# A change to a kernel

A Trainium2 kernel in raw Bass. Each change is traced through the code before it is run; then its result is given, and at the end why.

## The inputs

From the reference program:

~~~python
kernel_name = 'mk_prb_d1_jaxref_r4_d9dd17'
~~~

The reference program's inputs, by name, type and shape:

~~~text
L0_attn_x: float32 [8, 1024, 256]
L0_attn_Wq: float32 [256, 256]
L0_attn_Wk: float32 [128, 256]
L0_attn_Wv: float32 [128, 256]
L0_attn_Wo: float32 [256, 256]
L0_attn_bo: float32 [256]
L0_ffn_weight_q: int8 [256, 256]
L0_ffn_weight_scale: float32 [256]
L0_ffn_bias: float32 [256]
~~~

## The kernel

This version passes the check below. Parts that the changes do not touch are left out, as marked.

~~~python
from contextlib import ExitStack
import numpy as np
import concourse.bass as bass
import concourse.mybir as mybir
from concourse.alu_op_type import AluOpType as ALU
F32 = mybir.dt.float32
BF16 = mybir.dt.bfloat16
I8 = mybir.dt.int8
I32 = mybir.dt.int32
ACT = mybir.ActivationFunctionType
AX_X = mybir.AxisListType.X
P = 128
BATCH, SEQ, EMBED = 8, 1024, 256
HEADS, KV_HEADS, HEAD_DIM = 16, 8, 16
GROUP = HEADS // KV_HEADS
TOKENS = BATCH * SEQ
TILES = TOKENS // P
UNITS = BATCH * KV_HEADS
BLOCKS = SEQ // P
HALF = SEQ // 2
EC = EMBED // P
PARTS = 3
QK_CHUNKS = 3
PAIRS = ((3, 0, 0, 0, 1), (2, 1, 0, 0, 1), (1, 2, 0, 0, 0))
SPLIT_ROWS = sum(p[0] for p in PAIRS) * HEAD_DIM
ALIBI_ROWS = 3 * BLOCKS
ROW_K = SPLIT_ROWS + ALIBI_ROWS
MAX_ROWS = 2
COL_K = ROW_K + MAX_ROWS
# ... lines 30 to 32 left out
Q_MAX = 127.0
# ... lines 34 to 39 stand in the diff
PBUFS = 4
SLOTS = 2 * BLOCKS
ROW_SET = 3 + 1 + GROUP * 3 + 1
COL_SET = ROW_SET + GROUP * MAX_ROWS
def alibi_rows():
    tok = np.arange(SEQ)
    block, inside = tok // P, tok % P
# ... lines 47 to 53 stand in the diff
    dist = -abs(np.arange(P)[:, None] - np.arange(P)[None, :]).astype(np.float64)
# ... lines 55 to 57 left out
def build(nc, x, wqk_t, wv_t, wo_t, w8_t, w_scale, bias_attn, bias_lin, q_alibi, k_alibi, diag,
          eye, parts_dram, out):
    ctx = ExitStack()
    with ctx:
        def sb(name, shape, dt=F32):
            return ctx.enter_context(nc.sbuf_tensor(name, shape, dt))
        def sem(name):
            return ctx.enter_context(nc.semaphore(name))
        wqk = sb("wqk", [P, EC, QK_CHUNKS * P])
        wv = sb("wv", [P, EC, P])
        wo = sb("wo", [P, EC, EMBED])
        w8_words = sb("w8_words", [P, EC, EMBED // 4], I32)
        w8 = sb("w8", [P, EC, EMBED], BF16)
        wscale = sb("wscale", [P, EMBED])
        bias = sb("bias", [P, EMBED])
        bias2 = sb("bias2", [P, EMBED])
        eye_f = sb("eye_f", [P, P])
        eye_b = sb("eye_b", [P, P], BF16)
        half_pow = sb("half_pow", [P, 1])
        base = sb("base", [P, RING, EMBED])
# ... lines 78 to 80 left out
        xn = sb("xn", [P, 2, EMBED])
# ... lines 82 to 95 stand in the diff
        d_row = sb("d_row", [P, 2, GROUP * P], BF16)
        k_col = sb("k_col", [P, 2, SEQ], BF16)
        q_col = sb("q_col", [P, 2, GROUP, SEQ], BF16)
# ... lines 99 to 101 left out
        neg_max = sb("neg_max", [P, 2, MAX_ROWS * BLOCKS], BF16)
        neg_max_t = sb("neg_max_t", [MAX_ROWS * BLOCKS, 2, P], BF16)
        probs = sb("probs", [P, PBUFS, GROUP, SEQ])
# ... lines 105 to 121 stand in the diff
        xn_ready = sem("xn_ready")
        xscale_ready = sem("xscale_ready")
        xq_ready = sem("xq_ready")
        xn_turned = sem("xn_turned")
        xn_t_ready = sem("xn_t_ready")
        qkv_made = sem("qkv_made")
# ... lines 128 to 134 stand in the diff
        lin_made = sem("lin_made")
        lin_scaled = sem("lin_scaled")
        base_ready = sem("base_ready")
# ... lines 138 to 140 left out
        row_scores = sem("row_scores")
# ... lines 142 to 144 left out
        max_t_ready = sem("max_t_ready")
# ... lines 146 to 151 left out
        att_normed = sem("att_normed")
        att_tile_ready = sem("att_tile_ready")
        att_turned = sem("att_turned")
        att_t_ready = sem("att_t_ready")
# ... lines 156 to 162 stand in the diff
            eng.wait_ge(s, value)
        def wait_apart(eng, s, value):
            if isinstance(value, int) and value <= 0:
                return
            if not isinstance(value, int):
                eng.wait_ge(consts_loaded, CONSTS)
            eng.wait_ge(s, value)
# ... lines 170 to 178 left out
        def run_units(eng, unit):
            for first, end, prep, prev, proj, row_heads, row_set in SEGMENTS:
                flags = dict(prep=prep, prev=prev, proj=proj, row_heads=row_heads, row_set=row_set)
                if end - first == 1:
                    unit(first, first % 2, flags)
                else:
                    assert (end - first) % 2 == 0
# ... lines 186 to 202 stand in the diff
        @block.sync
        def _(sp):
            def load_x(t):
                sp.dma_start(base[:, bass.ds(t % RING, 1), :].rearrange("p a d -> p (a d)"),
# ... lines 207 to 213 stand in the diff
            def load_set(u, k_dst, q_dst, d_dst, k_rows, done):
                g, tok = u % KV_HEADS, (u // KV_HEADS) * SEQ
# ... lines 216 to 239 left out
            def place_max(u, par, e):
                wait_apart(sp, max_t_ready, GROUP * u + e + 1)
                for m in range(MAX_ROWS):
                    sp.dma_start(q_col[ROW_K + m:ROW_K + m + 1, par, e, :].rearrange(
# ... lines 244 to 306 stand in the diff
        def _(pool):
# ... lines 308 to 310 left out
            pool.wait_ge(consts_loaded, CONSTS)
# ... lines 312 to 314 left out
            def find_rstd(t, par):
                wait_apart(pool, stats_ready, 2 * (t + 1))
                wait_apart(pool, xn_ready, t - 1)
                pool.tensor_scalar(rstd[:, par, 0:1], mean_var[:, par, 1:2], LN_EPS, 1.0, ALU.add,
                                   ALU.mult).then_inc(rstd_ready, 1)
# ... lines 320 to 392 stand in the diff
                dve.bn_aggr(mean_var[:, par, :], stats[:, par, :]).then_inc(stats_ready, 1)
            def normalise(t, par):
                dve.wait_ge(stats_ready, 2 * t + 2)
                dve.wait_ge(rstd_ready, 2 * (t + 1))
                wait(dve, xq_ready, 3 * (t - 1))
                wait(dve, xn_turned, t - 1)
                dve.tensor_scalar(xn[:, par, :], x_at(t), mean_var[:, par, 0:1], rstd[:, par, 1:2],
                                  ALU.subtract, ALU.mult).then_inc(xn_ready, 1)
            def find_scale(t, par):
                dve.wait_ge(xn_ready, t + 1)
                wait(dve, lin_scaled, t - 1)
                dve.tensor_reduce(amax[:, par, :], xn[:, par, :], AX_X, ALU.max,
                                  apply_absolute_value=True).then_inc(xscale_ready, 1)
                dve.wait_ge(xscale_ready, 3 * t + 1)
                dve.tensor_scalar(xscale[:, par, :], amax[:, par, :], Q_EPS, 1.0 / Q_MAX, ALU.max,
# ... lines 408 to 424 stand in the diff
                    wait(dve, max_split, 2 * (n - 1))
                dve.tensor_reduce(row_max[:, e, qb:qb + 1], ps_row[qb % 2][:, :], AX_X,
                                  ALU.max).then_inc(row_max_found, 1)
            def split_max(n, e):
                dve.wait_ge(row_max_found, BLOCKS * (n + 1))
                wait(dve, max_turned, n - 1)
                dve.tensor_scalar(neg_max[:, e, 0:BLOCKS], row_max[:, e, :], -1.0, None,
                                  ALU.mult).then_inc(max_split, 1)
                dve.wait_ge(max_split, 2 * n + 1)
                dve.scalar_tensor_tensor(out=neg_max[:, e, BLOCKS:2 * BLOCKS], in0=row_max[:, e, :],
# ... lines 435 to 443 stand in the diff
                turned = ps_work[:, :].rearrange("p (s e h c) -> p e h s c", s=4, e=GROUP, h=2)
                dve.reciprocal(rsum[:, :, :],
                               ps_work[:, :].rearrange("p (s j c) -> p s j c", s=4, j=4)[
                                   :, :, :, HEAD_DIM:HEAD_DIM + 1].rearrange(
                                       "p s j c -> p s (j c)")).then_inc(rsum_ready, 1)
                dve.wait_ge(rsum_ready, u + 1)
                for e in range(GROUP):
                    dst = att[:, bass.ds(u // KV_HEADS % 2 * BLOCKS, BLOCKS),
                              bass.ds(u % KV_HEADS * GROUP * HEAD_DIM + e * HEAD_DIM, HEAD_DIM)]
                    sums = rsum[:, :, 2 * e:2 * e + 2].rearrange("p s h -> p h s").unsqueeze(3)
                    dve.tensor_tensor(dst.rearrange("p (h s) c -> p h s c", h=2),
# ... lines 455 to 466 stand in the diff
                for s in range(SLOTS):
                    if s < BLOCKS and f["row_heads"] >= 1:
                        reduce_block(GROUP * u + 3, 1, s)
# ... lines 470 to 533 stand in the diff
                    wait(act, pv_done, BLOCKS * u + c - PBUFS + 1)
                for h in range(2):
                    act.wait_ge(col_scores, 2 * SLOTS * u + 2 * s + h + 1)
                    act.activation(probs[:, c % PBUFS, e, h * HALF:(h + 1) * HALF], ps_col[h][:, :],
                                   ACT.Exp, scale=SCALE).then_inc(exp_done, 1)
            def keep_pv(u):
# ... lines 540 to 549 stand in the diff
                for s in range(SLOTS):
# ... lines 551 to 615 stand in the diff
                q = q_row[0:ROW_K, par, e, qb * P:(qb + 1) * P]
                for h in range(2):
                    here = ps_row[qb % 2][:, h * HALF:(h + 1) * HALF]
                    mm = pe.matmul(here, q, k_row[0:ROW_K, par, h * HALF:(h + 1) * HALF], start=True,
                                   stop=(h != diag_half))
                    if h == diag_half:
                        mm = pe.matmul(here[:, diag_at:diag_at + P], eye_b[:, :],
                                       d_row[:, par, e * P:(e + 1) * P], start=False, stop=True)
# ... lines 624 to 643 stand in the diff
                k = k_col[0:COL_K, par, c * P:(c + 1) * P]
                for h in range(2):
                    wait(pe, exp_done, 2 * SLOTS * u + 2 * s + h - 1)
# ... lines 647 to 652 left out
            def pv_block(u, par, c):
# ... lines 654 to 661 left out
                mm.then_inc(pv_done, 1)
            def turn_pv(u):
                pe.wait_ge(pv_copied, u + 1)
                for s in range(4):
# ... lines 666 to 685 stand in the diff
                    col_block(u, par, s)
                    if s < BLOCKS and f["row_heads"] >= 1:
                        row_block(GROUP * u + 3, 1 - par, 1, s)
                    if s >= BLOCKS and f["row_heads"] >= 2:
                        if s == BLOCKS:
                            wait_row_set(u + 2, par)
                        row_block(GROUP * u + 4, par, 0, s - BLOCKS)
                    if s == 1 and f["prev"]:
# ... lines 694 to 750 stand in the diff
# ... lines 751 to 771 left out
    parts_dram = nc.dram_tensor("parts_dram", (QK_CHUNKS * P, PARTS, TOKENS), BF16).ap()
# ... lines 773 to 776 left out
~~~

## The check

Each version is built for the chip and then run in the instruction-level simulator with its race detector on. The run must end, and the outputs must be finite and agree with the reference within bounds. A version can fail by a data race, a semaphore race, a deadlock, NaN or inf, wrong values, a read of memory that it has not written, or a refusal by the build. The simulator fills memory that was never written with NaN and refuses most reads of bytes that still belong to an earlier tile.

## Change 1, to the kernel above

~~~diff
--- before.py
+++ after.py
@@ -34,6 +34,8 @@
 ROUND = 12582912.0
 SCALE = HEAD_DIM ** -0.5
 PREP_AHEAD = 11
+FIRST_TILES = 9
+BULK_TILES = 10
 OUT_BEHIND = 9
 RING = 32
 ATT_RING = 16
@@ -47,7 +49,7 @@
     onehot = (block[None, :] == np.arange(BLOCKS)[:, None]).astype(np.float64)
     far = np.arange(BLOCKS)[:, None] - block[None, :]
     q = np.stack([2.0 ** -(1 + e) * np.concatenate([onehot, onehot, onehot * inside])
-                  for e in range(GROUP)])
+                  for e in range(GROUP)], 1)
     one = np.concatenate([-float(P) * abs(far), np.sign(far) * inside[None, :], -np.sign(far) * 1.0])
     k = np.stack([np.concatenate([4.0 ** -g * one, np.ones((MAX_ROWS, SEQ))])
                   for g in range(KV_HEADS)])
@@ -82,14 +84,14 @@
         amax = sb("amax", [P, 2, 1])
         xscale = sb("xscale", [P, 2, 1])
         xinv = sb("xinv", [P, 2, 1])
+        xclip = sb("xclip", [P, EMBED])
         xround = sb("xround", [P, EMBED])
-        xint = sb("xint", [P, EMBED])
         xq = sb("xq", [P, 2, EMBED], BF16)
         xn_t = sb("xn_t", [P, EC, P])
         xq_t = sb("xq_t", [P, EC, P], BF16)
-        rest = sb("rest", [P, QK_CHUNKS * P])
+        rest = sb("rest", [P, 2, QK_CHUNKS * P])
         parts = sb("parts", [P, 2, PARTS, QK_CHUNKS * P], BF16)
-        lin = sb("lin", [P, EMBED])
+        lin = sb("lin", [P, 2, EMBED])
         v_all = sb("v_all", [P, RING, P])
         k_row = sb("k_row", [P, 2, SEQ], BF16)
         q_row = sb("q_row", [P, 2, GROUP, SEQ], BF16)
@@ -105,17 +107,20 @@
         pv_out = sb("pv_out", [P, HALF])
         rsum = sb("rsum", [P, 4, 4])
         att = sb("att", [P, ATT_RING, EMBED])
-        att_tile = sb("att_tile", [P, EMBED])
-        att_t = sb("att_t", [P, EC, P])
+        att_tile = sb("att_tile", [P, 2, EMBED])
+        att_t = sb("att_t", [P, 2, EC, P])
         out_tile = sb("out_tile", [P, 2, EMBED])
         ps_row = [ctx.enter_context(nc.psum_tensor(f"ps_row{i}", [P, SEQ], F32)) for i in range(2)]
         ps_col = [ctx.enter_context(nc.psum_tensor(f"ps_col{i}", [P, HALF], F32)) for i in range(2)]
         ps_pv = ctx.enter_context(nc.psum_tensor("ps_pv", [P, HALF], F32))
         ps_work = ctx.enter_context(nc.psum_tensor("ps_work", [P, HALF], F32))
-        work_b = ps_work[:, :].bitcast(BF16)
+        early = [(ps_row[i][:, 0:HALF], ps_row[i][:, HALF:SEQ]) for i in range(2)]
+        work = (ps_work[:, :], ps_work[:, :])
         consts_loaded = sem("consts_loaded")
+        alibi_loaded = sem("alibi_loaded")
         consts_made = sem("consts_made")
         w8_ready = sem("w8_ready")
+        first_x_loaded = [sem(f"first_x_loaded{i}") for i in range(2)]
         x_loaded = sem("x_loaded")
         stats_ready = sem("stats_ready")
         rstd_ready = sem("rstd_ready")
@@ -128,7 +133,8 @@
         v_kept = sem("v_kept")
         high_ready = sem("high_ready")
         rest_ready = sem("rest_ready")
-        parts_ready = sem("parts_ready")
+        middle_ready = sem("middle_ready")
+        low_ready = sem("low_ready")
         parts_stored = sem("parts_stored")
         xq_turned = sem("xq_turned")
         xq_t_ready = sem("xq_t_ready")
@@ -156,7 +162,8 @@
         projected = sem("projected")
         out_ready = sem("out_ready")
         out_stored = [sem(f"out_stored{i}") for i in range(2)]
-        CONSTS = 16 * 16
+        CONSTS = 16 * 8
+        ALIBI = 16 * 2
         def wait(eng, s, value):
             if isinstance(value, int) and value <= 0:
                 return
@@ -186,17 +193,14 @@
                     with eng.Fori(first, end - 1, 2) as u0:
                         for j in range(2):
                             unit(u0 + j, (first + j) % 2, flags)
-        def prepare_first(eng, prepare):
-            prepare(0, 0)
-            with eng.Fori(1, PREP_AHEAD - 1, 2) as t0:
+        def staggered(eng, first, end, step):
+            step(first, None, first % 2)
+            step(first + 1, first, (first + 1) % 2)
+            with eng.Fori(first + 2, end - 2, 2) as t0:
                 for j in range(2):
-                    prepare(t0 + j, (1 + j) % 2)
-        def project_last(eng, project):
-            first = UNITS - OUT_BEHIND
-            with eng.Fori(first, TILES - 1, 2) as t0:
-                for j in range(2):
-                    project(t0 + j, (first + j) % 2)
-            project(TILES - 1, (TILES - 1) % 2)
+                    step(t0 + j, t0 + j - 1, (first + j) % 2)
+            step(end - 1, end - 2, (end - 1) % 2)
+            step(None, end - 1, end % 2)
         def bank_half(block):
             return block // (BLOCKS // 2), (block % (BLOCKS // 2)) * P
         block = ctx.enter_context(nc.Block())
@@ -207,7 +211,7 @@
                              x[bass.ds(t * P, P), :]).then_inc(x_loaded, 16)
             def store_parts(t, par):
                 wait_apart(sp, parts_stored, 16 * QK_CHUNKS * t)
-                wait_apart(sp, parts_ready, 2 * (t + 1))
+                wait_apart(sp, low_ready, t + 1)
                 for c in range(QK_CHUNKS):
                     sp.dma_start(parts_dram[c * P:(c + 1) * P, :, bass.ds(t * P, P)],
                                  parts[:, par, :, c * P:(c + 1) * P]).then_inc(parts_stored, 16)
@@ -244,63 +248,72 @@
                         "p (a r) -> p a r", a=BLOCKS),
                         neg_max_t[m * BLOCKS:(m + 1) * BLOCKS, e, :]).then_inc(
                             col_set_loaded[par], 16)
-            for dst, src in ((wqk, wqk_t), (wv, wv_t), (wo, wo_t), (w8_words, w8_t)):
+            sp.dma_start(base[:, 0, :], x[0:P, :]).then_inc(first_x_loaded[0], 16)
+            sp.dma_start(eye_f[:, :], eye).then_inc(consts_loaded, 16)
+            sp.dma_start(base[:, 1:BULK_TILES, :],
+                         x[P:BULK_TILES * P, :].rearrange("(t p) d -> p t d", p=P)).then_inc(
+                             first_x_loaded[1], 16)
+            for dst, src in ((wqk, wqk_t), (wv, wv_t), (w8_words, w8_t), (wo, wo_t)):
                 sp.dma_start(dst[:, :, :], src.rearrange("(c p) n -> p c n", p=P)).then_inc(
                     consts_loaded, 16)
             for dst, src in ((wscale, w_scale), (bias, bias_attn), (bias2, bias_lin)):
                 sp.dma_start(dst[:, :], src.unsqueeze(0).broadcast_to([P, EMBED])).then_inc(
                     consts_loaded, 16)
-            sp.dma_start(eye_f[:, :], eye).then_inc(consts_loaded, 16)
-            for s in range(2):
-                for e in range(GROUP):
-                    for dst in (q_row, q_col):
-                        sp.dma_start(dst[SPLIT_ROWS:ROW_K, s, e, :], q_alibi[e]).then_inc(
-                            consts_loaded, 16)
-            load_x(0)
-            def prepare(t, par):
-                wait_apart(sp, x_loaded, 16 * (t + 1))
-                load_x(t + 1)
-                store_parts(t, par)
-            prepare_first(sp, prepare)
-            wait_apart(sp, parts_stored, 16 * QK_CHUNKS * PREP_AHEAD)
+            load_x(BULK_TILES)
+            for dst in (q_row, q_col):
+                sp.dma_start(dst[SPLIT_ROWS:ROW_K, :, :, :].rearrange("r s e n -> r s (e n)"),
+                             q_alibi.rearrange("r e n -> r (e n)").unsqueeze(1).broadcast_to(
+                                 [ALIBI_ROWS, 2, GROUP * SEQ])).then_inc(alibi_loaded, 16)
+            def next_x(t):
+                wait_apart(sp, x_loaded, 16 * (t - BULK_TILES))
+                load_x(t)
+            store_parts(0, 0)
+            with sp.Fori(1, BLOCKS - 2, 2) as t0:
+                for j in range(2):
+                    store_parts(t0 + j, (1 + j) % 2)
+            store_parts(BLOCKS - 1, (BLOCKS - 1) % 2)
+            sp.wait_ge(parts_stored, 16 * QK_CHUNKS * BLOCKS)
             load_row_set(0, 0)
+            store_parts(8, 0)
             load_row_set(1, 1)
             load_col_set(0, 0)
+            store_parts(9, 1)
             place_max(0, 0, 0)
+            store_parts(10, 0)
             place_max(0, 0, 1)
-            wait_apart(sp, row_scores, GROUP * BLOCKS)
+            sp.wait_ge(row_scores, GROUP * BLOCKS)
             load_row_set(2, 0)
             def unit(u, par, f):
                 if f["prep"]:
                     if f["proj"]:
                         wait_apart(sp, out_ready, u - OUT_BEHIND)
-                    wait_apart(sp, x_loaded, 16 * (u + PREP_AHEAD))
-                    if not (isinstance(u, int) and u == 0):
-                        load_x(u + PREP_AHEAD)
+                    next_x(u + PREP_AHEAD)
                 not_last = not (isinstance(u, int) and u == UNITS - 1)
                 if not_last:
                     wait_apart(sp, col_scores, 2 * SLOTS * u)
                     load_col_set(u + 1, 1 - par)
                     place_max(u + 1, 1 - par, 0)
-                if f["prep"]:
-                    store_parts(u + PREP_AHEAD, (par + PREP_AHEAD) % 2)
+                if f["proj"]:
+                    store_out(u - OUT_BEHIND, (par + OUT_BEHIND) % 2)
                 if not_last:
                     place_max(u + 1, 1 - par, 1)
                 if f["row_set"]:
                     wait_apart(sp, row_scores, BLOCKS * GROUP * (u + 2))
-                    if f["prep"]:
-                        wait_apart(sp, parts_stored, 16 * QK_CHUNKS * (u + PREP_AHEAD))
-                    else:
-                        wait_apart(sp, parts_stored, 16 * QK_CHUNKS * TILES)
+                    wait_apart(sp, parts_stored,
+                               16 * QK_CHUNKS * (u + PREP_AHEAD if f["prep"] else TILES))
                     load_row_set(u + 3, 1 - par)
-                if f["proj"]:
-                    store_out(u - OUT_BEHIND, (par + OUT_BEHIND) % 2)
+                if f["prep"]:
+                    store_parts(u + PREP_AHEAD, (par + PREP_AHEAD) % 2)
             def store_out(t, par):
                 wait_apart(sp, out_ready, t + 1)
                 sp.dma_start(out[bass.ds(t * P, P), :], out_tile[:, par, :]).then_inc(
                     out_stored[par], 16)
             run_units(sp, unit)
-            project_last(sp, store_out)
+            first = TILES - OUT_BEHIND
+            with sp.Fori(first, TILES - 2, 2) as t0:
+                for j in range(2):
+                    store_out(t0 + j, (first + j) % 2)
+            store_out(TILES - 1, (TILES - 1) % 2)
             for s in out_stored:
                 wait_apart(sp, s, 16 * TILES // 2)
         @block.gpsimd
@@ -320,73 +333,64 @@
                 wait_apart(pool, rstd_ready, 2 * t + 1)
                 pool.tensor_tensor(rstd[:, par, 1:2], rstd[:, par, 0:1], half_pow[:, :],
                                    ALU.pow).then_inc(rstd_ready, 1)
-            def quantise(t, par):
-                wait_apart(pool, xscale_ready, 3 * (t + 1))
-                wait_apart(pool, xq_ready, 3 * t)
-                pool.tensor_scalar(xround[:, :], xn[:, par, :], xinv[:, par, :], ROUND, ALU.mult,
-                                   ALU.add).then_inc(xq_ready, 1)
-                wait_apart(pool, xq_ready, 3 * t + 1)
-                pool.tensor_scalar(xint[:, :], xround[:, :], -ROUND, 1.0, ALU.add,
-                                   ALU.mult).then_inc(xq_ready, 1)
-                wait_apart(pool, xq_ready, 3 * t + 2)
-                wait_apart(pool, xq_turned, t - 1)
-                pool.tensor_scalar(xq[:, par, :], xint[:, :], Q_MAX, -Q_MAX - 1, ALU.min,
-                                   ALU.max).then_inc(xq_ready, 1)
-            def split_rest(t, par):
-                wait_apart(pool, rest_ready, t + 1)
-                wait_apart(pool, parts_stored, 16 * QK_CHUNKS * (t - 1))
-                pool.tensor_copy(parts[:, par, 1, :], rest[:, :]).then_inc(parts_ready, 1)
-                wait_apart(pool, parts_ready, 2 * t + 1)
-                pool.tensor_tensor(parts[:, par, 2, :], rest[:, :], parts[:, par, 1, :],
-                                   ALU.subtract).then_inc(parts_ready, 1)
-            def add_linear(t):
+            def find_low(t, par):
+                wait_apart(pool, middle_ready, t + 1)
+                pool.tensor_tensor(parts[:, par, 2, :], rest[:, par, :], parts[:, par, 1, :],
+                                   ALU.subtract).then_inc(low_ready, 1)
+            def add_linear(t, par):
+                here = base[:, bass.ds(t % RING, 1), :].rearrange("p a d -> p (a d)")
                 wait_apart(pool, lin_scaled, t + 1)
-                here = base[:, bass.ds(t % RING, 1), :].rearrange("p a d -> p (a d)")
-                pool.tensor_tensor(lin[:, :], lin[:, :], wscale[:, :], ALU.mult).then_inc(
-                    base_ready, 1)
                 pool.tensor_tensor(here, here, bias[:, :], ALU.add).then_inc(base_ready, 1)
-                wait_apart(pool, base_ready, 3 * t + 2)
-                pool.tensor_tensor(here, here, lin[:, :], ALU.add).then_inc(base_ready, 1)
+                wait_apart(pool, base_ready, 2 * t + 1)
+                pool.tensor_tensor(here, here, lin[:, par, :], ALU.add).then_inc(base_ready, 1)
             def gather_v(u, par):
                 wait_apart(pool, pv_done, BLOCKS * (u - 1))
                 src = v_all[:, bass.ds((u // KV_HEADS) % (RING // BLOCKS) * BLOCKS, BLOCKS),
                             bass.ds(u % KV_HEADS * HEAD_DIM, HEAD_DIM)]
                 pool.tensor_copy(v_unit[:, par, :, 0:HEAD_DIM], src).then_inc(v_unit_ready, 1)
-            def take_att(t):
-                wait_apart(pool, att_turned, t)
-                pool.tensor_copy(att_tile[:, :], att[:, bass.ds(t % ATT_RING, 1), :].rearrange(
+            def take_att(t, par):
+                pool.tensor_copy(att_tile[:, par, :], att[:, bass.ds(t % ATT_RING, 1), :].rearrange(
                     "p a d -> p (a d)")).then_inc(att_tile_ready, 1)
-            def prepare(t, par):
-                find_rstd(t, par)
-                quantise(t, par)
-                split_rest(t, par)
-                add_linear(t)
-            prepare_first(pool, prepare)
-            wait_apart(pool, v_kept, BLOCKS)
+            find_rstd(0, 0)
+            find_rstd(1, 1)
+            def first_step(new, old, par):
+                if new is not None and not (isinstance(new, int) and new + 1 < 2):
+                    find_rstd(new + 1, 1 - par)
+                if old is not None:
+                    find_low(old, 1 - par)
+                    add_linear(old, 1 - par)
+            staggered(pool, 0, FIRST_TILES, first_step)
+            for t in range(FIRST_TILES, PREP_AHEAD):
+                if t > FIRST_TILES:
+                    find_rstd(t, t % 2)
+                find_low(t, t % 2)
+                add_linear(t, t % 2)
             gather_v(0, 0)
             def unit(u, par, f):
+                t, tpar = u + PREP_AHEAD, (par + PREP_AHEAD) % 2
+                if f["proj"]:
+                    wait_apart(pool, att_normed, GROUP * (u - 1))
+                    wait_apart(pool, att_turned, u - OUT_BEHIND)
+                    take_att(u - OUT_BEHIND, (par + OUT_BEHIND) % 2)
                 if not (isinstance(u, int) and u == UNITS - 1):
                     wait_apart(pool, v_kept, u + PREP_AHEAD if f["prep"] else TILES)
                     gather_v(u + 1, 1 - par)
-                if f["proj"]:
-                    wait_apart(pool, att_normed, GROUP * (u - 1))
-                    take_att(u - OUT_BEHIND)
                 if f["prep"]:
-                    prepare(u + PREP_AHEAD, (par + PREP_AHEAD) % 2)
+                    find_rstd(t, tpar)
+                    find_low(t, tpar)
+                    add_linear(t, tpar)
             run_units(pool, unit)
-            def last(t, par):
-                wait_apart(pool, att_normed, GROUP * UNITS)
-                take_att(t)
-            project_last(pool, last)
+            def last_step(new, old, par):
+                if new is not None:
+                    wait_apart(pool, att_normed, GROUP * UNITS)
+                    wait_apart(pool, att_turned, new - 1)
+                    take_att(new, par)
+            staggered(pool, TILES - OUT_BEHIND, TILES, last_step)
         @block.vector
         def _(dve):
-            dve.wait_ge(consts_loaded, CONSTS)
-            dve.tensor_copy(w8[:, :, :], w8_words[:, :, :].bitcast(I8)).then_inc(w8_ready, 1)
-            dve.tensor_copy(eye_b[:, :], eye_f[:, :]).then_inc(w8_ready, 1)
             def x_at(t):
                 return base[:, bass.ds(t % RING, 1), :].rearrange("p a d -> p (a d)")
             def find_stats(t, par):
-                dve.wait_ge(x_loaded, 16 * (t + 1))
                 wait(dve, rstd_ready, 2 * (t - 1))
                 dve.bn_stats(stats[:, par, :], x_at(t)).then_inc(stats_ready, 1)
                 wait_apart(dve, stats_ready, 2 * t + 1)
@@ -408,17 +412,51 @@
                                   ALU.mult).then_inc(xscale_ready, 1)
                 dve.wait_ge(xscale_ready, 3 * t + 2)
                 dve.reciprocal(xinv[:, par, :], xscale[:, par, :]).then_inc(xscale_ready, 1)
-            def find_rest(t, par):
+            def quantise(t, par):
+                dve.wait_ge(xscale_ready, 3 * (t + 1))
+                wait(dve, xq_ready, 3 * t)
+                dve.tensor_scalar(xclip[:, :], xn[:, par, :], xinv[:, par, :], Q_MAX, ALU.mult,
+                                  ALU.min).then_inc(xq_ready, 1)
+                dve.wait_ge(xq_ready, 3 * t + 1)
+                dve.tensor_scalar(xround[:, :], xclip[:, :], -Q_MAX - 1, ROUND, ALU.max,
+                                  ALU.add).then_inc(xq_ready, 1)
+                dve.wait_ge(xq_ready, 3 * t + 2)
+                wait(dve, xq_turned, t - 1)
+                dve.tensor_scalar(xq[:, par, :], xround[:, :], -ROUND, None,
+                                  ALU.add).then_inc(xq_ready, 1)
+            def find_rest(t, par, bank):
                 dve.wait_ge(high_ready, t + 1)
-                wait(dve, parts_ready, 2 * t)
-                dve.tensor_tensor(rest[:, :], ps_work[:, 0:QK_CHUNKS * P], parts[:, par, 0, :],
+                wait(dve, low_ready, t - 1)
+                dve.tensor_tensor(rest[:, par, :], bank[:, 0:QK_CHUNKS * P], parts[:, par, 0, :],
                                   ALU.subtract).then_inc(rest_ready, 1)
-            def prepare(t, par):
-                find_stats(t, par)
-                normalise(t, par)
-                find_scale(t, par)
-                find_rest(t, par)
-            prepare_first(dve, prepare)
+                dve.wait_ge(rest_ready, t + 1)
+                dve.tensor_copy(parts[:, par, 1, :], rest[:, par, :]).then_inc(middle_ready, 1)
+            def scale_lin(t, par, bank):
+                dve.wait_ge(lin_made, t + 1)
+                wait(dve, base_ready, 2 * (t - 1))
+                dve.scalar_tensor_tensor(out=lin[:, par, :], in0=bank[:, 0:EMBED],
+                                         scalar=xscale[:, par, :], in1=wscale[:, :], op0=ALU.mult,
+                                         op1=ALU.mult).then_inc(lin_scaled, 1)
+            dve.wait_ge(first_x_loaded[0], 16)
+            find_stats(0, 0)
+            dve.wait_ge(first_x_loaded[1], 16)
+            find_stats(1, 1)
+            dve.wait_ge(consts_loaded, CONSTS)
+            dve.tensor_copy(eye_b[:, :], eye_f[:, :]).then_inc(w8_ready, 1)
+            dve.tensor_copy(w8[:, :, :], w8_words[:, :, :].bitcast(I8)).then_inc(w8_ready, 1)
+            def first_step(new, old, par):
+                if new is not None:
+                    normalise(new, par)
+                    if not (isinstance(new, int) and new == 0):
+                        find_stats(new + 1, 1 - par)
+                if old is not None:
+                    find_rest(old, 1 - par, early[1 - par][1])
+                if new is not None:
+                    find_scale(new, par)
+                    quantise(new, par)
+                if old is not None:
+                    scale_lin(old, 1 - par, early[1 - par][0])
+            staggered(dve, 0, FIRST_TILES, first_step)
             def reduce_block(n, e, qb):
                 dve.wait_ge(row_scores, BLOCKS * n + qb + 1)
                 if qb == 0:
@@ -435,9 +473,22 @@
                                          scalar=-1.0, in1=neg_max[:, e, 0:BLOCKS], op0=ALU.mult,
                                          op1=ALU.subtract).then_inc(max_split, 1)
             for n in range(3):
+                t = FIRST_TILES + n
                 for qb in range(BLOCKS):
                     reduce_block(n, n % 2, qb)
+                    if t < PREP_AHEAD:
+                        if qb == 0 and n > 0:
+                            dve.wait_ge(x_loaded, 16 * (t - BULK_TILES + 1))
+                            find_stats(t, t % 2)
+                        if qb == 1:
+                            normalise(t, t % 2)
+                            find_scale(t, t % 2)
+                            quantise(t, t % 2)
+                        if qb == 5:
+                            find_rest(t, t % 2, work[1])
                 split_max(n, n % 2)
+                if t < PREP_AHEAD:
+                    scale_lin(t, t % 2, work[0])
             def norm(u):
                 dve.wait_ge(pv_turned, u + 1)
                 wait(dve, att_normed, GROUP * u)
@@ -455,12 +506,12 @@
                                       turned[:, e, :, :, 0:HEAD_DIM],
                                       sums.broadcast_to([P, 2, 4, HEAD_DIM]),
                                       ALU.mult).then_inc(att_normed, 1)
-            def finish(t, par):
+            def finish(t, par, bank):
                 dve.wait_ge(projected, t + 1)
-                dve.wait_ge(base_ready, 3 * (t + 1))
+                dve.wait_ge(base_ready, 2 * (t + 1))
                 stored = (t - par) // 2
                 wait(dve, out_stored[par], 16 * stored)
-                dve.tensor_tensor(out_tile[:, par, :], ps_work[:, 0:EMBED], x_at(t),
+                dve.tensor_tensor(out_tile[:, par, :], bank[:, 0:EMBED], x_at(t),
                                   ALU.add).then_inc(out_ready, 1)
             def unit(u, par, f):
                 t, tpar = u + PREP_AHEAD, (par + PREP_AHEAD) % 2
@@ -470,64 +521,72 @@
                     if s >= BLOCKS and f["row_heads"] >= 2:
                         reduce_block(GROUP * u + 4, 0, s - BLOCKS)
                     if s == 2 and f["prep"]:
+                        wait(dve, x_loaded, 16 * (t - BULK_TILES + 1))
                         find_stats(t, tpar)
-                    if s == 3 and f["prep"]:
+                    if s == 3 and f["prev"]:
+                        norm(u - 1)
+                    if s == 4 and f["prep"]:
                         normalise(t, tpar)
-                    if s == 4 and f["prev"]:
-                        norm(u - 1)
                     if s == 5 and f["prep"]:
                         find_scale(t, tpar)
-                    if s == 7 and f["prep"]:
-                        find_rest(t, tpar)
+                    if s == 6 and f["prep"]:
+                        quantise(t, tpar)
                     if s == 7 and f["row_heads"] >= 1:
                         split_max(GROUP * u + 3, 1)
+                    if s == 7 and f["proj"]:
+                        finish(u - OUT_BEHIND, (par + OUT_BEHIND) % 2, work[1])
+                    if s == 11 and f["prep"]:
+                        find_rest(t, tpar, work[1])
                     if s == 15 and f["row_heads"] >= 2:
                         split_max(GROUP * u + 4, 0)
-                    if s == 15 and f["proj"]:
-                        finish(u - OUT_BEHIND, (par + OUT_BEHIND) % 2)
+                    if s == 15 and f["prep"]:
+                        scale_lin(t, tpar, work[0])
             run_units(dve, unit)
             norm(UNITS - 1)
-            project_last(dve, finish)
+            def last_step(new, old, par):
+                if old is not None:
+                    finish(old, 1 - par, early[1 - par][1])
+            staggered(dve, TILES - OUT_BEHIND, TILES, last_step)
         @block.scalar
         def _(act):
-            def keep_xn_t(t):
+            def keep_xn_t(t, bank):
                 act.wait_ge(xn_turned, t + 1)
                 wait(act, qkv_made, t)
-                act.activation(xn_t[:, :, :].rearrange("p c n -> p (c n)"), ps_work[:, 0:EMBED],
+                act.activation(xn_t[:, :, :].rearrange("p c n -> p (c n)"), bank[:, 0:EMBED],
                                ACT.Copy).then_inc(xn_t_ready, 1)
-            def keep_qkv(t, par):
+            def keep_qkv(t, par, bank):
                 act.wait_ge(qkv_made, t + 1)
                 act.activation(v_all[:, bass.ds(t % RING, 1), :].rearrange("p a d -> p (a d)"),
-                               ps_work[:, QK_CHUNKS * P:], ACT.Copy).then_inc(v_kept, 1)
+                               bank[:, QK_CHUNKS * P:], ACT.Copy).then_inc(v_kept, 1)
                 wait(act, parts_stored, 16 * QK_CHUNKS * (t - 1))
-                act.activation(parts[:, par, 0, :], ps_work[:, 0:QK_CHUNKS * P],
+                act.activation(parts[:, par, 0, :], bank[:, 0:QK_CHUNKS * P],
                                ACT.Copy).then_inc(high_ready, 1)
-            def keep_xq_t(t):
+            def keep_xq_t(t, bank):
                 act.wait_ge(xq_turned, t + 1)
                 wait(act, lin_made, t)
-                act.activation(xq_t[:, :, :].rearrange("p c n -> p (c n)"), work_b[:, 0:EMBED],
-                               ACT.Copy).then_inc(xq_t_ready, 1)
-            def keep_lin(t, par):
-                act.wait_ge(lin_made, t + 1)
-                act.wait_ge(xscale_ready, 3 * t + 2)
-                wait(act, base_ready, 3 * t)
-                act.activation(lin[:, :], ps_work[:, 0:EMBED], ACT.Copy,
-                               scale=xscale[:, par, :]).then_inc(lin_scaled, 1)
-            def prepare(t, par):
-                keep_xn_t(t)
-                keep_qkv(t, par)
-                keep_xq_t(t)
-                keep_lin(t, par)
-            prepare_first(act, prepare)
+                act.activation(xq_t[:, :, :].rearrange("p c n -> p (c n)"),
+                               bank.bitcast(BF16)[:, 0:EMBED], ACT.Copy).then_inc(xq_t_ready, 1)
+            def first_step(new, old, par):
+                if new is not None:
+                    keep_xn_t(new, early[par][0])
+                if old is not None:
+                    keep_xq_t(old, early[1 - par][0])
+                if new is not None:
+                    keep_qkv(new, par, early[par][1])
+            staggered(act, 0, FIRST_TILES, first_step)
             def keep_max_t(u, par, e):
                 act.wait_ge(max_turned, GROUP * u + e + 1)
                 if not (isinstance(u, int) and u == 0):
                     act.wait_ge(col_set_loaded[1 - par],
                                 16 * COL_SET * ((u - 1 - (1 - par)) // 2 + 1))
-                act.activation(neg_max_t[:, e, :], work_b[0:MAX_ROWS * BLOCKS, 0:P],
-                               ACT.Copy).then_inc(max_t_ready, 1)
-            keep_max_t(0, 0, 0)
-            keep_max_t(0, 0, 1)
+                act.activation(neg_max_t[:, e, :], work[0].bitcast(BF16)[
+                    0:MAX_ROWS * BLOCKS, 0:P], ACT.Copy).then_inc(max_t_ready, 1)
+            for n in range(2):
+                t = FIRST_TILES + n
+                keep_xn_t(t, work[0])
+                keep_qkv(t, t % 2, work[1])
+                keep_xq_t(t, work[0])
+                keep_max_t(0, 0, n)
             def exps(u, s):
                 c, e = s // GROUP, s % GROUP
                 if e == 0:
@@ -540,10 +599,9 @@
                 act.wait_ge(pv_done, BLOCKS * (u + 1))
                 wait(act, pv_turned, u)
                 act.activation(pv_out[:, :], ps_pv[:, :], ACT.Copy).then_inc(pv_copied, 1)
-            def keep_att_t(t):
+            def keep_att_t(t, par, bank):
                 act.wait_ge(att_turned, t + 1)
-                wait(act, projected, t)
-                act.activation(att_t[:, :, :].rearrange("p c n -> p (c n)"), ps_work[:, 0:EMBED],
+                act.activation(att_t[:, par, :, :].rearrange("p c n -> p (c n)"), bank[:, 0:EMBED],
                                ACT.Copy).then_inc(att_t_ready, 1)
             def unit(u, par, f):
                 t, tpar = u + PREP_AHEAD, (par + PREP_AHEAD) % 2
@@ -551,65 +609,72 @@
                     if s == 2 and f["prev"]:
                         keep_pv(u - 1)
                     exps(u, s)
-                    if s == 1 and not (isinstance(u, int) and u == UNITS - 1):
+                    if s == 0 and not (isinstance(u, int) and u == UNITS - 1):
                         keep_max_t(u + 1, 1 - par, 0)
-                    if s == 5 and f["prep"]:
-                        keep_xn_t(t)
-                    if s == 6 and f["prep"]:
-                        keep_qkv(t, tpar)
+                    if s == 4 and f["proj"]:
+                        wait(act, projected, u - OUT_BEHIND)
+                        keep_att_t(u - OUT_BEHIND, (par + OUT_BEHIND) % 2, work[0])
                     if s == 8 and f["prep"]:
-                        keep_xq_t(t)
+                        keep_xn_t(t, work[0])
                     if s == 9 and f["row_heads"] >= 1:
                         keep_max_t(u + 1, 1 - par, 1)
                     if s == 10 and f["prep"]:
-                        keep_lin(t, tpar)
-                    if s == 12 and f["proj"]:
-                        keep_att_t(u - OUT_BEHIND)
+                        keep_qkv(t, tpar, work[1])
+                    if s == 12 and f["prep"]:
+                        keep_xq_t(t, work[0])
             run_units(act, unit)
             keep_pv(UNITS - 1)
-            project_last(act, lambda t, par: keep_att_t(t))
+            def last_step(new, old, par):
+                if new is not None:
+                    wait(act, projected, new - 1)
+                    keep_att_t(new, par, early[par][0])
+            staggered(act, TILES - OUT_BEHIND, TILES, last_step)
         @block.tensor
         def _(pe):
-            def turn_xn(t, par):
+            def turn_xn(t, par, bank):
                 pe.wait_ge(xn_ready, t + 1)
                 for c in range(EC):
-                    mm = pe.transpose(ps_work[:, c * P:(c + 1) * P], xn[:, par, c * P:(c + 1) * P],
+                    mm = pe.transpose(bank[:, c * P:(c + 1) * P], xn[:, par, c * P:(c + 1) * P],
                                       eye_f[:, :])
                 mm.then_inc(xn_turned, 1)
-            def make_qkv(t):
+            def make_qkv(t, bank):
                 pe.wait_ge(xn_t_ready, t + 1)
                 for m in range(QK_CHUNKS):
                     for c in range(EC):
-                        pe.matmul(ps_work[:, m * P:(m + 1) * P], wqk[:, c, m * P:(m + 1) * P],
+                        pe.matmul(bank[:, m * P:(m + 1) * P], wqk[:, c, m * P:(m + 1) * P],
                                   xn_t[:, c, :], start=(c == 0), stop=(c == EC - 1))
                 for c in range(EC):
-                    mm = pe.matmul(ps_work[:, QK_CHUNKS * P:], xn_t[:, c, :], wv[:, c, :],
+                    mm = pe.matmul(bank[:, QK_CHUNKS * P:], xn_t[:, c, :], wv[:, c, :],
                                    start=(c == 0), stop=(c == EC - 1))
                 mm.then_inc(qkv_made, 1)
-            def turn_xq(t, par):
+            def turn_xq(t, par, bank):
                 pe.wait_ge(xq_ready, 3 * (t + 1))
                 for c in range(EC):
-                    mm = pe.transpose(work_b[:, c * P:(c + 1) * P], xq[:, par, c * P:(c + 1) * P],
-                                      eye_b[:, :])
+                    mm = pe.transpose(bank.bitcast(BF16)[:, c * P:(c + 1) * P],
+                                      xq[:, par, c * P:(c + 1) * P], eye_b[:, :])
                 mm.then_inc(xq_turned, 1)
-            def make_lin(t):
+            def make_lin(t, bank):
                 pe.wait_ge(xq_t_ready, t + 1)
                 for c in range(EC):
-                    mm = pe.matmul(ps_work[:, 0:EMBED], xq_t[:, c, :], w8[:, c, :], start=(c == 0),
+                    mm = pe.matmul(bank[:, 0:EMBED], xq_t[:, c, :], w8[:, c, :], start=(c == 0),
                                    stop=(c == EC - 1))
                 mm.then_inc(lin_made, 1)
             def free_after_max(n):
                 wait(pe, max_t_ready, n)
             pe.wait_ge(consts_loaded, CONSTS)
             pe.wait_ge(w8_ready, 2)
-            def prepare(t, par):
-                wait(pe, lin_scaled, t)
-                turn_xn(t, par)
-                make_qkv(t)
-                pe.wait_ge(rest_ready, t + 1)
-                turn_xq(t, par)
-                make_lin(t)
-            prepare_first(pe, prepare)
+            def first_step(new, old, par):
+                if new is not None:
+                    wait(pe, lin_scaled, new - 1)
+                    turn_xn(new, par, early[par][0])
+                if old is not None:
+                    turn_xq(old, 1 - par, early[1 - par][0])
+                if new is not None:
+                    wait(pe, rest_ready, new - 1)
+                    make_qkv(new, early[par][1])
+                if old is not None:
+                    make_lin(old, early[1 - par][0])
+            staggered(pe, 0, FIRST_TILES, first_step)
             def row_block(n, par, e, qb):
                 wait(pe, row_max_found, BLOCKS * n + qb - 1)
                 diag_half, diag_at = bank_half(qb)
@@ -624,20 +689,34 @@
                 mm.then_inc(row_scores, 1)
             def turn_max(n, e):
                 pe.wait_ge(max_split, 2 * (n + 1))
-                pe.transpose(work_b[0:MAX_ROWS * BLOCKS, 0:P], neg_max[:, e, :],
+                pe.transpose(work[0].bitcast(BF16)[0:MAX_ROWS * BLOCKS, 0:P], neg_max[:, e, :],
                              eye_b[:, :]).then_inc(max_turned, 1)
             def wait_row_set(u, par):
                 pe.wait_ge(row_set_loaded[par], 16 * ROW_SET * ((u - par) // 2 + 1))
-            pe.wait_ge(lin_scaled, PREP_AHEAD)
+            pe.wait_ge(lin_scaled, FIRST_TILES)
+            pe.wait_ge(rest_ready, FIRST_TILES)
+            pe.wait_ge(alibi_loaded, ALIBI)
             wait_row_set(0, 0)
             for n in range(3):
+                t = FIRST_TILES + n
                 if n == 2:
                     wait_row_set(1, 1)
                 for qb in range(BLOCKS):
                     row_block(n, n // 2, n % 2, qb)
-                if n < 2:
-                    free_after_max(n)
-                    turn_max(n, n % 2)
+                    if qb == 0 and n > 0:
+                        pe.wait_ge(lin_scaled, t)
+                        turn_max(n - 1, (n - 1) % 2)
+                    if t < PREP_AHEAD:
+                        if qb == 3:
+                            free_after_max(n)
+                            turn_xn(t, t % 2, work[0])
+                        if qb == 4:
+                            make_qkv(t, work[1])
+                        if qb == 6:
+                            pe.wait_ge(rest_ready, t + 1)
+                            turn_xq(t, t % 2, work[0])
+                        if qb == 7:
+                            make_lin(t, work[0])
             def col_block(u, par, s):
                 c, e = s // GROUP, s % GROUP
                 diag_half, diag_at = bank_half(c)
@@ -666,20 +745,21 @@
                     mm = pe.transpose(ps_work[:, s * P:(s + 1) * P], pv_out[:, s * P:(s + 1) * P],
                                       eye_f[:, :])
                 mm.then_inc(pv_turned, 1)
-            def turn_att(t):
+            def turn_att(t, par, bank):
                 pe.wait_ge(att_tile_ready, t + 1)
                 for c in range(EC):
-                    mm = pe.transpose(ps_work[:, c * P:(c + 1) * P], att_tile[:, c * P:(c + 1) * P],
+                    mm = pe.transpose(bank[:, c * P:(c + 1) * P], att_tile[:, par, c * P:(c + 1) * P],
                                       eye_f[:, :])
                 mm.then_inc(att_turned, 1)
-            def project(t):
+            def project(t, par, bank):
                 pe.wait_ge(att_t_ready, t + 1)
                 for c in range(EC):
-                    mm = pe.matmul(ps_work[:, 0:EMBED], att_t[:, c, :], wo[:, c, :], start=(c == 0),
-                                   stop=(c == EC - 1))
+                    mm = pe.matmul(bank[:, 0:EMBED], att_t[:, par, c, :], wo[:, c, :],
+                                   start=(c == 0), stop=(c == EC - 1))
                 mm.then_inc(projected, 1)
             def unit(u, par, f):
                 t, tpar = u + PREP_AHEAD, (par + PREP_AHEAD) % 2
+                before = u - OUT_BEHIND, (par + OUT_BEHIND) % 2
                 for s in range(SLOTS):
                     if s == 0:
                         pe.wait_ge(col_set_loaded[par], 16 * COL_SET * ((u - par) // 2 + 1))
@@ -694,57 +774,52 @@
                         pv_block(u - 1, 1 - par, BLOCKS - 1)
                     if s >= 3 and s % 2:
                         pv_block(u, par, (s - 3) // 2)
-                    if s == 1 and not (isinstance(u, int) and u == UNITS - 1):
-                        if f["proj"]:
-                            wait(pe, out_ready, u - OUT_BEHIND)
-                        elif f["prep"]:
-                            pe.wait_ge(lin_scaled, u + PREP_AHEAD)
+                    if s == 0 and not (isinstance(u, int) and u == UNITS - 1):
+                        pe.wait_ge(lin_scaled, u + PREP_AHEAD if f["prep"] else TILES)
                         free_after_max(GROUP * u + 2)
                         turn_max(GROUP * u + 2, 0)
-                    if s == 3 and f["prev"]:
-                        wait(pe, out_ready, u - OUT_BEHIND if f["proj"] else 0)
+                    if s == 2 and f["prev"]:
                         free_after_max(GROUP * u + 3 if not (isinstance(u, int) and u == UNITS - 1)
                                        else GROUP * u + 2)
                         turn_pv(u - 1)
-                    if s == 5 and f["prep"]:
-                        free_after_max(GROUP * u + 3)
-                        if f["prev"]:
+                    if s == 4 and f["proj"]:
+                        pe.wait_ge(att_normed, GROUP * u)
+                        turn_att(*before, work[0])
+                    if s == 6 and f["proj"]:
+                        project(*before, work[1])
+                    if s == 8 and f["prep"]:
+                        if f["proj"]:
+                            pe.wait_ge(out_ready, u - OUT_BEHIND + 1)
+                        elif f["prev"]:
                             pe.wait_ge(att_normed, GROUP * u)
-                        turn_xn(t, tpar)
-                    if s == 6 and f["prep"]:
-                        make_qkv(t)
-                    if s == 8 and f["prep"]:
-                        pe.wait_ge(rest_ready, t + 1)
-                        turn_xq(t, tpar)
+                        else:
+                            free_after_max(GROUP * u + 3)
+                        turn_xn(t, tpar, work[0])
                     if s == 9 and f["row_heads"] >= 1:
                         if f["prep"]:
-                            pe.wait_ge(xq_t_ready, t + 1)
-                        elif f["prev"]:
-                            pe.wait_ge(att_normed, GROUP * u)
+                            pe.wait_ge(xn_t_ready, t + 1)
+                        else:
+                            pe.wait_ge(out_ready, u - OUT_BEHIND + 1)
                         turn_max(GROUP * u + 3, 1)
                     if s == 10 and f["prep"]:
                         free_after_max(GROUP * u + 4)
-                        make_lin(t)
-                    if s == 12 and f["proj"]:
-                        if f["prep"]:
-                            pe.wait_ge(lin_scaled, t + 1)
-                        elif f["row_heads"] >= 1:
-                            free_after_max(GROUP * u + 4)
-                        else:
-                            pe.wait_ge(att_normed, GROUP * u)
-                        turn_att(u - OUT_BEHIND)
-                    if s == 14 and f["proj"]:
-                        project(u - OUT_BEHIND)
+                        make_qkv(t, work[1])
+                    if s == 12 and f["prep"]:
+                        pe.wait_ge(rest_ready, t + 1)
+                        turn_xq(t, tpar, work[0])
+                    if s == 14 and f["prep"]:
+                        make_lin(t, work[0])
             run_units(pe, unit)
             pv_block(UNITS - 1, (UNITS - 1) % 2, BLOCKS - 1)
             pe.wait_ge(out_ready, UNITS - OUT_BEHIND)
             turn_pv(UNITS - 1)
-            pe.wait_ge(att_normed, GROUP * UNITS)
-            def last(t, par):
-                pe.wait_ge(out_ready, t)
-                turn_att(t)
-                project(t)
-            project_last(pe, last)
+            def last_step(new, old, par):
+                if new is not None:
+                    turn_att(new, par, early[par][0])
+                if old is not None:
+                    wait(pe, out_ready, old - 1)
+                    project(old, 1 - par, early[1 - par][1])
+            staggered(pe, TILES - OUT_BEHIND, TILES, last_step)
 def kernel(**inputs):
     import concourse.bacc as bacc
     from concourse.bass_utils import run_bass_kernel_spmd
~~~

### Trace

1. Hunks in order.
- Constants: adds `FIRST_TILES = 9`, `BULK_TILES = 10`.
- `alibi_rows`: stacks q on axis 1.
- Buffers: `xclip` replaces `xint`; `rest`, `lin`, `att_tile`, `att_t` gain a parity.
- PSUM: `early` names the four `ps_row` banks; both `work` entries are `ps_work`.
- Semaphores: adds `alibi_loaded`, `first_x_loaded`, `middle_ready`, `low_ready`; drops `parts_ready`; CONSTS becomes 16*8.
- `staggered` replaces both helper loops.
- Sync: bulk x load, new order of stores and sets.
- Pool: loses quantising and the wscale product.
- Vector: gains `quantise`, the middle part and `scale_lin`.
- Scalar: banks become arguments, `keep_lin` goes.
- Tensor: early pipeline, tiles 9 and 10 inside the row loop, new slots for every `ps_work` user except `turn_max(GROUP * u + 3, 1)`, which stays at s9.

2. Counts. Const DMAs: eye_f, four weights, three vectors = 8, so 128 matches CONSTS. Alibi: q_row and q_col = 2. Tile 0 and tiles 1..9 have their own semaphores; `load_x(10)` gives x_loaded 16. Unit 0 runs `next_x(11)`: waits 16, reaches 32; vector waits 16*(11-10+1) = 32. Unit 52 loads tile 63. These agree.

3. Loop bounds. The old `Fori(55, 63, 2)` followed by `project(63)` makes the end exclusive. `staggered(0, 9)`: 0, 1, Fori(2,7,2) gives 2..7, then 8, then `step(None, 8, 1)`, old parity 0. `staggered(55, 64)`: 55, 56, 57..62, 63, then old 63 with parity 1. Sync's store loops cover 0..7 and 55..63. No tile is lost or doubled.

4. Early banks. Does `turn_xn(new)` overwrite early[par][0] before tile new-2 is finished? `wait(pe, lin_scaled, new - 1)` covers `scale_lin(new-2)`. `turn_xq(old)` overwrites transposed xn: `make_qkv(old)` already waited `xn_t_ready` old+1. `make_qkv(new)` overwrites early[par][1] after `wait(pe, rest_ready, new - 1)`; `find_rest` follows `high_ready`, which follows the v copy on scalar's strict FIFO. Each accumulation group finishes before the next start flag in its bank, so cleared written-bits do no harm.

5. Can the early pipeline lock? Step 4, old 3: vector does `normalise(4)` (rstd 10, from pool's step 3), `find_stats(5)` (rstd_ready 8), `find_rest(3)` (qkv 3 made in tensor's step 3), `find_scale(4)` (lin_scaled 3), `quantise(4)`, then `scale_lin(3)`. Tensor does turn_xn(4), turn_xq(3), wait rest_ready 3 (find_rest(2), already issued), make_qkv(4), make_lin(3). Scalar's keep_xn_t(4), keep_xq_t(3), keep_qkv(4) need only those. keep_qkv(4) waits parts_stored 48*3, tile 2, whose low part is pool's step 3. Every arrow points back.

6. Single and double buffers. rest[par]: `wait(dve, low_ready, t - 1)` covers tile t-2. lin[par]: `base_ready` 2(t-1) covers pool's read of t-2. xscale[par]: find_scale waits lin_scaled t-1. xn[par]: xq_ready 3(t-1) and xn_turned t-1. xclip and xround: xq_ready 3t+1, 3t+2, and 3t before reuse. The middle copy waits `rest_ready`, as the Trainium skill (VectorE page) requires, since the drain does not protect same-engine read-after-write. Clipping before rounding to [-128, 127] gives the same integers as clipping after. `scale_lin` has one PSUM input, one [P,1] scalar and one SBUF input: legal.

7. Start to row loop. Tensor waits lin_scaled 9 and rest_ready 9, so all `ps_row` banks are read out; alibi is waited too.
n=0: turn_xn(9) at qb 3, qkv at 4, turn_xq after rest_ready 10 at 6, lin at 7; vector's find_rest(9) sits after reduce qb 5, whose scores are already issued. scale_lin(9) follows split_max(0).
n=1: `lin_scaled` 10, turn_max(0), then free_after_max(1) before turn_xn(10).
n=2: lin_scaled 11, turn_max(1). Scalar's order xn, qkv, xq, max matches.

8. Sync in that phase: could store 8 starve keep_qkv(10), which needs 48*9? Store 8 precedes load_row_set(1,1) and both place_max calls; it needs low_ready 9 from the last early step. Store 9 precedes place_max(0), store 10 precedes place_max(1); neither depends on the DMA after it. Closed.

9. Middle unit, u=20, t=31, on `ps_work`:
- s0: lin_scaled 31 (tiles through 30), max 42; scalar copies at s0.
- s2: max_t_ready 43, turn_pv(19); scalar's keep_pv(19) comes before exps(2), and col_block(2) needs only exps 0 and 1.
- s3: norm(19).
- s4: att_normed 40, turn_att(11).
- s6: project after att_t_ready.
- s7: finish(11).
- s8: out_ready 12, turn_xn(31).
- s9: xn_t_ready 32, turn_max(43).
- s10: max_t_ready 44, make_qkv.
- s12: rest_ready 32, turn_xq.
- s14: make_lin; s15: scale_lin.
Every transfer has a wait by the next writer, so neither overwrite nor bank collision is left. Unit 0 takes `free_after_max(3)` at s8; units 1..8 take att_normed.

10. Sync in unit u: store_out at s7, place_max at s9, row set, then store_parts. Does load_row_set(8) at u=5 have its tokens? It waits 48*16 and stores through tile 15 were issued in unit 4. Buffer reuse is guarded by row_scores 16(u+2). No forward wait on this unit's later store.

11. Attention ring. norm(16) reuses batch 0's blocks in unit 17 and itself has no wait on pool. finish(7) in unit 16 waited projected 8, which follows the turn and take of tile 7. Ordered. Pool's take of tile t waits att_turned t, stricter than two parities need. Removing the v_kept wait before gather_v(0,0) is covered by add_linear(10), reached through lin_scaled, rest_ready and high_ready.

12. Tail. Units 53..62: s9 waits out_ready u-8; s0 waits lin_scaled 64. Unit 63: turn_pv(62) waits max 128; the final turn_pv waits out_ready 55. Afterwards early[par][0] is reused for tile new after project(new-2) waited att_t_ready; early[1-par][1] waits out_ready old-1. The last row scores were reduced before turn_max(127). att_t[par] is held by projected new-1. Pool's att_normed 128 reaches tensor through att_tile_ready.

13. Legality. Alibi source is [24, 1, 2048] broadcast to [24, 2, 2048], matching the destination, if the DRAM declaration follows the array; that line is left out. `bank.bitcast(BF16)` is now also applied to a slice of a 1024-wide tensor; 512 fp32 read as bf16 leaves columns 0:256 in the same bank. SBUF growth is about 4.5 KiB, small beside a printed sum near 150 KiB. PSUM stays at 8 banks.

14. Weighing. No fault is found. The riskiest new access is the early phase's reuse of the row-score banks, closed by `pe.wait_ge(lin_scaled, FIRST_TILES)` with `pe.wait_ge(rest_ready, FIRST_TILES)`; next is the reshuffled `ps_work`, closed at s8 by `pe.wait_ge(out_ready, u - OUT_BEHIND + 1)`. The remaining doubt is in left-out declarations and segments. The forecast is a pass.

Verdict before the run: it passes the check (chance of passing: 83 in 100).

### Result

The version passed the check.

## Why change 1 passed

A near version deadlocked:

~~~text
DeadlockException: Deadlock detected!
simulate(): machine quiescent with 43 timeline(s) still parked — deadlock:
  core 0 I-1578: parked on SemWait { wait: SyncWait { sync_type: semaphore, id: 107, ant_name: Some("stats_ready"), wait_mode: sem_ge_reg, wait_value: None, wait_reg: Some("Pool_tmp_1574") }, receive_overhead_ns: 8 }
  core 0 I-2135: parked on SemWait { wait: SyncWait { sync_type: semaphore, id: 106, ant_name: Some("x_loaded"), wait_mode: sem_ge_imm, wait_value: Some(32), wait_reg: None }, receive_overhead_ns: 11 }
[cut]
~~~

From that version to this one (the hunks that bear on the fault; 9 others are left out):

~~~diff
--- before.py
+++ after.py
@@ -36,5 +36,5 @@
 PREP_AHEAD = 11
 FIRST_TILES = 9
-BULK_TILES = 8
+BULK_TILES = 10
 OUT_BEHIND = 9
 RING = 32
@@ -267,15 +269,13 @@
                 load_x(t)
             store_parts(0, 0)
-            with sp.Fori(1, BULK_TILES - 2, 2) as t0:
+            with sp.Fori(1, BLOCKS - 2, 2) as t0:
                 for j in range(2):
                     store_parts(t0 + j, (1 + j) % 2)
-            store_parts(BULK_TILES - 1, (BULK_TILES - 1) % 2)
-            sp.wait_ge(parts_stored, 16 * QK_CHUNKS * BULK_TILES)
+            store_parts(BLOCKS - 1, (BLOCKS - 1) % 2)
+            sp.wait_ge(parts_stored, 16 * QK_CHUNKS * BLOCKS)
             load_row_set(0, 0)
-            next_x(9)
             store_parts(8, 0)
             load_row_set(1, 1)
             load_col_set(0, 0)
-            next_x(10)
             store_parts(9, 1)
             place_max(0, 0, 0)
@@ -443,16 +438,16 @@
                                          scalar=xscale[:, par, :], in1=wscale[:, :], op0=ALU.mult,
                                          op1=ALU.mult).then_inc(lin_scaled, 1)
+            dve.wait_ge(first_x_loaded[0], 16)
             find_stats(0, 0)
             dve.wait_ge(first_x_loaded[1], 16)
-            stats_of(1, 1)
+            find_stats(1, 1)
             dve.wait_ge(consts_loaded, CONSTS)
             dve.tensor_copy(eye_b[:, :], eye_f[:, :]).then_inc(w8_ready, 1)
             dve.tensor_copy(w8[:, :, :], w8_words[:, :, :].bitcast(I8)).then_inc(w8_ready, 1)
-            dve.wait_ge(x_loaded, 2 * 16)
             def first_step(new, old, par):
                 if new is not None:
                     normalise(new, par)
                     if not (isinstance(new, int) and new == 0):
-                        stats_of(new + 1, 1 - par)
+                        find_stats(new + 1, 1 - par)
                 if old is not None:
                     find_rest(old, 1 - par, early[1 - par][1])
@@ -484,4 +479,5 @@
                     if t < PREP_AHEAD:
                         if qb == 0 and n > 0:
+                            dve.wait_ge(x_loaded, 16 * (t - BULK_TILES + 1))
                             find_stats(t, t % 2)
                         if qb == 1:
~~~

The easiest place to break was the start, where vector must get as far as `find_rest(7)` and its middle copy before sync can pass its wait for 384 on `parts_stored`. The code decides it: a load that vector waits for must be issued before any sync wait that needs the work vector does after that wait.

Here `load_x(BULK_TILES)` and the two first loads come before every store. With `BULK_TILES = 10` the bulk load fills tiles 1 to 9. `first_step` takes statistics of tiles 2 to 9, all covered by `dve.wait_ge(first_x_loaded[1], 16)`. Tile 10 waits later, `16 * (t - BULK_TILES + 1)` = 16, which that early `load_x` gives.

The near version had `BULK_TILES = 8`. Its bulk load ended at tile 7, `load_x(8)` gave 16, and the second 16 came from `next_x(9)`, behind `sp.wait_ge(parts_stored, 16 * QK_CHUNKS * BULK_TILES)` = 384. Vector stood at `dve.wait_ge(x_loaded, 2 * 16)` before its first `normalise`, so no part could be made or stored. The message shows this: I-2135 is parked on `x_loaded` with immediate 32, likely that line, and I-1578 is a Pool register wait on `stats_ready`, a count that only vector raises. The printed Pool code would stop at `find_rstd(2)` on an immediate 6, so that wait cannot be placed from the lines shown. The later order of `ps_work` users is held by the waits the trace quotes; the simulator pass settles nothing about a chip.

The trace in hindsight. The forecast was right. Steps 4, 5, 7 and 9 carried it, with bank reuse and pipeline order; their counts recompute. Step 2 counted `x_loaded` correctly but never asked whether tiles 2 to 9 are present before sync's wait for 384, the ordering that the near version broke.

Step 11 is false in part: "Pool's take of tile t waits att_turned t" holds in `unit`, where the value is u - 9 = t. In the tail `last_step` waits `new - 1`, which two parities need.

The alibi shape in step 13 and the unit flags used in steps 9 and 12 rested on left-out lines; the pass settles both for the simulator.

To carry over. When loads are bulked and a prologue is pipelined ahead, list each tile the prologue reads and check that its load is issued before the loading queue's first wait on the prologue's own results.
